# A change to a kernel

A Trainium2 kernel in Tile for eight cores. Each change is traced through the code before it is run; then its result is given, and at the end why.

## The inputs

From the reference program:

~~~python
kernel_name = 'mk_xattn_seq_d1_seqx_r4_6362f5'
~~~

The reference program's inputs, by name, type and shape, before any split over the cores:

~~~text
x: bfloat16 [16, 112, 320]
ctx_768: bfloat16 [16, 375, 192]
L0_xattn_n1_g: bfloat16 [320]
L0_xattn_n1_b: bfloat16 [320]
L0_xattn_q1: bfloat16 [320, 320]
L0_xattn_k1: bfloat16 [320, 320]
L0_xattn_v1: bfloat16 [320, 320]
L0_xattn_o1_w: bfloat16 [320, 320]
L0_xattn_o1_b: bfloat16 [320]
L0_xattn_n2_g: bfloat16 [320]
L0_xattn_n2_b: bfloat16 [320]
L0_xattn_q2: bfloat16 [320, 320]
L0_xattn_k2: bfloat16 [192, 320]
L0_xattn_v2: bfloat16 [192, 320]
L0_xattn_o2_w: bfloat16 [320, 320]
L0_xattn_o2_b: bfloat16 [320]
L0_xattn_n3_g: bfloat16 [320]
L0_xattn_n3_b: bfloat16 [320]
L0_xattn_ff_w1: bfloat16 [320, 2560]
L0_xattn_ff_b1: bfloat16 [2560]
L0_xattn_ff_w2: bfloat16 [1280, 320]
L0_xattn_ff_b2: bfloat16 [320]
~~~

## The kernel

This version passes the check below.

~~~python
import concourse.bass as bass
from concourse import mybir
from concourse.masks import make_identity
from concourse.kernels.custom_comms.mesh import tile_mesh_allgather_device
F32 = mybir.dt.float32
BF16 = mybir.dt.bfloat16
ALU = mybir.AluOpType
ACTF = mybir.ActivationFunctionType
N_CORES = 8
B = 2
T = 112
D = 320
H = 20
DH = 16
C = 192
J = 375
JC = 125
FF = 1280
EPS = 1e-5
SCALE = DH ** -0.5
S_LIMIT = 1e25
KS = 106
KN = 108
NG = 5
def input_shard_spec():
    ax = ("core_a", "core_b", "hbm")
    return {"x": (ax, None, None), "ctx_768": (ax, None, None)}
def head_of(g, a):
    if g < 2:
        return 8 * g + 2 * a
    if g < 4:
        return 8 * (g - 2) + 2 * a + 1
    return (16, 18, 17, 19)[a]
def kchunk_of(g):
    return (0, 1, 0, 1, 2)[g]
def kernel(tc, ins, outs):
    nc = tc.nc
    out = outs[0]
    p = "L0_xattn_"
    with tc.sbuf_pool(name="w", bufs=1) as wp, \
            tc.sbuf_pool(name="a", bufs=1) as ap_, \
            tc.sbuf_pool(name="rot", bufs=2) as rp, \
            tc.psum_pool(name="ps_s", bufs=2) as psS, \
            tc.psum_pool(name="ps_m", bufs=1) as psM:
        with tc.block(name="main", schedule_with_timeline_sim=True):
            def chunked(ap, n):
                return bass.AP(ap.tensor, ap.offset, [[n, KN], [KS * n, 3], [1, n]])
            def load_w(name, n):
                t = wp.tile([KN + 1, 3, n], BF16, name="w_" + name)
                nc.sync.dma_start(out=t[0:KN, :, :], in_=chunked(ins[p + name][:, :], n))
                return t
            def load_c(name):
                t = wp.tile([96, 2, D], BF16, name="w_" + name)
                nc.sync.dma_start(out=t[:], in_=ins[p + name].rearrange("(c k) n -> k c n", k=96))
                return t
            def row(name):
                return ins[p + name].rearrange("(o n) -> o n", o=1)
            xt = ap_.tile([T, B, D], BF16, name="xt")
            nc.sync.dma_start(out=xt[:], in_=ins["x"].rearrange("b t d -> t b d"))
            nc.scalar.preload_act_table(ACTF.Exp)
            warm_rhs = wp.tile([128, 512], BF16, name="warm_rhs")
            nc.vector.memset(warm_rhs[:].bitcast(F32), 0.0)
            vecA = wp.tile([2, D], BF16, name="vecA")
            vecB = wp.tile([4, D], BF16, name="vecB")
            for i, n in enumerate(["n1_g", "n1_b"]):
                nc.scalar.dma_start(out=vecA[i:i + 1, :], in_=row(n))
            ident = wp.tile([128, 128], BF16, name="ident")
            make_identity(nc, ident[:])
            mhalf = wp.tile([T, 1], F32, name="mhalf")
            nc.gpsimd.memset(mhalf[:], -0.5)
            ctx = ap_.tile([JC, B, 3, C], BF16, name="ctx")
            nc.sync.dma_start(out=ctx[:], in_=ins["ctx_768"].rearrange("b (j c) d -> j b c d", c=3))
            wk2 = load_c("k2")
            wq1 = load_w("q1", D)
            wk1 = load_w("k1", D)
            wv2 = load_c("v2")
            wv1 = load_w("v1", D)
            wo1 = load_w("o1_w", D)
            nc.sync.dma_start(out=wo1[KN:KN + 1, 2, :], in_=row("o1_b"))
            wq2 = load_w("q2", D)
            for i, n in enumerate(["n2_g", "n2_b", "n3_g", "n3_b"]):
                nc.sync.dma_start(out=vecB[i:i + 1, :], in_=row(n))
            wo2 = load_w("o2_w", D)
            nc.sync.dma_start(out=wo2[KN:KN + 1, 2, :], in_=row("o2_b"))
            w1 = load_w("ff_w1", 2 * FF)
            nc.sync.dma_start(out=w1[KN:KN + 1, 2, :], in_=row("ff_b1"))
            w2 = wp.tile([128, 10, D], BF16, name="w2")
            nc.sync.dma_start(out=w2[:], in_=ins[p + "ff_w2"].rearrange("(c k) n -> k c n", k=128))
            b2 = wp.tile([T, D], BF16, name="b2")
            nc.sync.dma_start(out=b2[:], in_=row("ff_b2").broadcast_to([T, D]))
            def q_weights(src, name, eng):
                t = wp.tile([KN, 3, NG, 128], BF16, name="qp_" + name)
                m = eng.memset(t[:].rearrange("p c g m -> p (c g m)").bitcast(F32), 0.0)
                if eng is nc.gpsimd:
                    later(m)
                tv = t[:].rearrange("p c g (m e d) -> p c (g m) e d", e=2, d=DH)
                sv = src[0:KN].rearrange("p c (m e d) -> p c m e d", e=2, d=DH)
                for e in range(2):
                    eng.tensor_copy(tv[:, :, 8 * e:8 * e + 8, e, :], sv[:, :, 0:8, e, :])
                    eng.tensor_copy(tv[:, :, 16 + 2 * e:18 + 2 * e, e, :], sv[:, :, 8:10, e, :])
                return t
            def k_weights(src, rows, nk, name, eng):
                t = wp.tile([rows, nk, 2, 64], BF16, name="kp_" + name)
                for e in range(2):
                    eng.tensor_copy(t[:, :, e, :], src[0:rows, :, 256:320])
                return t
            qx = []
            for b in range(B):
                t = ap_.tile([128, NG, 4, T], BF16, name="qx%d" % b)
                nc.gpsimd.memset(t[:].rearrange("p g a t -> p (g a t)").bitcast(F32), 0.0)
                qx.append(t)
            def queries(hT, b, wqp, q):
                for g0, g1 in ((0, 2), (2, NG)):
                    ps = psM.tile([128, 3, T], F32, name="psq", tag=("cw"[b] if g0 == 0 else "m%d" % b))
                    for g in range(g0, g1):
                        mm3(ps[:, g - g0, :], lambda c: wqp[:, c, g, :], lambda c: hT[0:KN, c, :])
                    nc.vector.tensor_copy(q[:, g0:g1, 0:T], ps[:, 0:g1 - g0, :])
                    for a in range(4):
                        r = slice(32 * a, 32 * a + 32)
                        nc.vector.tensor_copy(qx[b][r, g0:g1, a, :], q[r, g0:g1, 0:T])
            def load_gains(vec, n, name):
                gb = wp.tile([KN, 3, n], F32, name="gb" + name)
                psv = psM.tile([KN, 3, n], BF16, name="psv", tag="c")
                for c in range(3):
                    nc.tensor.transpose(psv[:, c, :], vec[:, KS * c:KS * c + KN], ident[0:n, 0:n])
                nc.vector.tensor_copy(gb[:], psv[:])
                nc.vector.memset(gb[0:2, 1:3, :], 0.0)
                return gb
            def warm(rhs, k, tag):
                ps = psM.tile([128, 512], F32, name="warm_ps", tag=tag)
                for _ in range(k):
                    nc.tensor.matmul(ps[:, 0:rhs.shape[1]], lhsT=warm_rhs[0:rhs.shape[0], 0:128], rhs=rhs, start=True,
                                     stop=True)
            last_ln1 = []
            def later(inst):
                tc.add_manual_dep(inst.ins, last_ln1[0].ins.name,
                                  mybir.DependencyInfo(mybir.DependencyClass.NoSync, mybir.DependencyReason.DATA),
                                  reason="pool order")
            def layernorm_T(src, gain, b, name, ones=False, hT=None):
                st = rp.tile([T, 6], F32, name="st_" + name, tag="st")
                mv = rp.tile([T, 2], F32, name="mv_" + name, tag="mv")
                rs = rp.tile([T, 1], F32, name="rs_" + name, tag="rs")
                xh = rp.tile([T, D], BF16, name="xh_" + name, tag="xh")
                if hT is None:
                    hT = ap_.tile([KN + 1, 3, T], BF16, name="hT_" + name)
                if ones:
                    nc.gpsimd.memset(hT[96:KN + 1, 2, :], 1.0)
                nc.vector.bn_stats(st[:], src)
                nc.vector.bn_aggr(mv[:], st[:])
                nc.vector.tensor_scalar_add(rs[:], mv[:, 1:2], EPS)
                pw = nc.gpsimd.tensor_tensor(rs[:], rs[:], mhalf[:], ALU.pow)
                if name == "l10":
                    last_ln1.append(pw)
                nc.vector.tensor_scalar(xh[:], src, mv[:, 0:1], rs[:], ALU.subtract, ALU.mult)
                pt = psM.tile([KN, 3, T], BF16, name="pt_" + name, tag="cw"[b])
                for c in range(3):
                    nc.tensor.transpose(pt[:, c, :], xh[:, KS * c:KS * c + KN], ident[0:T, 0:T])
                for c in range(3):
                    nc.vector.tensor_scalar(hT[0:KN, c, :], pt[:, c, :], gain[:, c, 0:1], gain[:, c, 1:2], ALU.mult, ALU.add)
                return hT
            def mm3(dst, lhs, rhs):
                for c in range(3):
                    nc.tensor.matmul(dst, lhsT=lhs(c), rhs=rhs(c), start=(c == 0), stop=(c == 2))
            def attn_out(O, b, wo, resid, name, rS):
                nc.vector.reciprocal(rS, O[0:T, :, DH])
                on = rp.tile([T, H, DH], BF16, name="on_" + name, tag="on")
                nc.vector.tensor_tensor(on[:], O[0:T, :, 0:DH], rS.unsqueeze(2).to_broadcast([T, H, DH]), ALU.mult)
                onf = on[:].rearrange("t h d -> t (h d)")
                pt = psM.tile([KN, 3, T], BF16, name="pto_" + name, tag="cw"[b])
                for c in range(3):
                    nc.tensor.transpose(pt[:, c, :], onf[:, KS * c:KS * c + KN], ident[0:T, 0:T])
                oT = oTs[name]
                nc.vector.tensor_copy(oT[0:KN, :, :], pt[:])
                po = psM.tile([T, D], F32, name="po_" + name, tag="m%d" % b)
                nc.tensor.matmul(po[:], lhsT=ident[0:T, 0:T], rhs=resid, start=True, stop=False)
                for c in range(3):
                    nc.tensor.matmul(po[:], lhsT=oT[0:KN + (c == 2), c, :], rhs=wo[0:KN + (c == 2), c, :],
                                     start=False, stop=(c == 2))
                return po
            warm(warm_rhs[:], 8, "w")
            gA = load_gains(vecA, 2, "A")
            h1 = [layernorm_T(xt[:, 0, :], gA[:, :, 0:2], 0, "l10")]
            wq1p = q_weights(wq1, "q1", nc.vector)
            wk1p = k_weights(wk1, KN, 3, "k1", nc.vector)
            P1 = ap_.tile([T, B, H, 128], BF16, name="P1")
            v1 = ap_.tile([T, B, H, DH + 1], BF16, name="v1")
            qk1 = []
            def project1(b):
                hT = h1[b]
                k = ap_.tile([128, 3 * T + 16], BF16, name="k1%d" % b)
                nc.gpsimd.memset(k[:, 3 * T:3 * T + 16], 0.0)
                q = ap_.tile([128, NG, 128], BF16, name="q1%d" % b)
                psk = psM.tile([128, 3, T], F32, name="psk", tag="m%d" % b)
                for i in range(3):
                    mm3(psk[:, i, :],
                        lambda c: (wk1[0:KN, c, 128 * i:128 * i + 128] if i < 2
                                   else wk1p[:, c, :, :].rearrange("p e m -> p (e m)")),
                        lambda c: hT[0:KN, c, :])
                nc.scalar.copy(k[:, 0:3 * T], psk[:].rearrange("p g t -> p (g t)"))
                queries(hT, b, wq1p, q)
                qk1.append((q, k))
            def scores1(b):
                k = qk1[b][1]
                for g0, gn in ((0, 2), (2, 2), (4, 1)):
                    S = psS.tile([128, 2, 512], F32, name="S", tag="S")
                    for i in range(gn):
                        ko = kchunk_of(g0 + i) * T
                        nc.tensor.matmul(S[:, i, 0:4 * T], lhsT=k[:, ko:ko + 128],
                                         rhs=qx[b][:, g0 + i, :, :].rearrange("p a t -> p (a t)"), start=True, stop=True)
                    nc.scalar.activation(P1[:, b, 4 * g0:4 * (g0 + gn), 0:T].rearrange("p (g a) t -> p g a t", a=4),
                                         S[0:T, 0:gn, 0:4 * T].rearrange("p g (a t) -> p g a t", t=T),
                                         ACTF.Exp, scale=SCALE)
            def values1(b):
                hT = h1[b]
                psc = psM.tile([T, D], F32, name="psc", tag="m%d" % b)
                mm3(psc[:], lambda c: hT[0:KN, c, :], lambda c: wv1[0:KN, c, :])
                nc.scalar.copy(v1[:, b, :, 0:DH], psc[:].rearrange("p (h d) -> p h d", d=DH))
            project1(0)
            h1.append(layernorm_T(xt[:, 1, :], gA[:, :, 0:2], 1, "l11"))
            wk2p = k_weights(wk2, 96, 2, "k2", nc.vector)
            ctxT = ap_.tile([96, 2, B, J], BF16, name="ctxT")
            k2T = ap_.tile([128, 3, B * J + 4], BF16, name="k2T")
            nc.gpsimd.memset(k2T[:, :, B * J:B * J + 4], 0.0)
            v2 = ap_.tile([JC, B, 3, H, DH + 1], BF16, name="v2")
            def ctx_t(b):
                pt = psS.tile([96, 2, 1024], BF16, name="pt_ctx", tag="S")
                ptv = pt[:, :, 0:768].rearrange("p c (j k) -> p c j k", j=3)
                for c in range(2):
                    for jc in range(3):
                        nc.tensor.transpose(ptv[:, c, jc, 0:JC], ctx[:, b, jc, 96 * c:96 * c + 96], ident[0:JC, 0:JC])
                for c in range(2):
                    nc.scalar.copy(ctxT[:, c, b, :].rearrange("p (c j) -> p c j", c=3), ptv[:, c, :, 0:JC])
            def k2_mm(dst, b, k):
                for c in range(2):
                    lhsT = (wk2[:, c, 128 * k:128 * k + 128] if k < 2
                            else wk2p[:, c, :, :].rearrange("p e m -> p (e m)"))
                    nc.tensor.matmul(dst, lhsT=lhsT, rhs=ctxT[:, c, b, :], start=(c == 0), stop=(c == 1))
            def v2_mm(dst, b, jc):
                for c in range(2):
                    nc.tensor.matmul(dst, lhsT=ctxT[:, c, b, jc * JC:(jc + 1) * JC], rhs=wv2[:, c, :],
                                     start=(c == 0), stop=(c == 1))
            def kv_01(b):
                ps = psS.tile([128, 2, 512], F32, name="ps_k2", tag="S")
                k2_mm(ps[:, 0, 0:J], b, 0)
                k2_mm(ps[:, 1, 0:J], b, 1)
                nc.scalar.copy(k2T[:, 0:2, b * J:(b + 1) * J], ps[:, :, 0:J])
            def kv_2v(b):
                ps = psS.tile([128, 2, 512], F32, name="ps_kv", tag="S")
                k2_mm(ps[:, 0, 0:J], b, 2)
                v2_mm(ps[0:JC, 1, 0:D], b, 0)
                nc.scalar.copy(k2T[:, 2, b * J:(b + 1) * J], ps[:, 0, 0:J])
                nc.scalar.copy(v2[:, b, 0, :, 0:DH], ps[0:JC, 1, 0:D].rearrange("p (h d) -> p h d", d=DH))
            def kv_v(b):
                ps = psS.tile([128, 2, 512], F32, name="ps_v2", tag="S")
                v2_mm(ps[0:JC, 0, 0:D], b, 1)
                v2_mm(ps[0:JC, 1, 0:D], b, 2)
                nc.scalar.copy(v2[:, b, 1:3, :, 0:DH], ps[0:JC, :, 0:D].rearrange("p c (h d) -> p c h d", d=DH))
            ctx_t(0)
            ctx_t(1)
            kv_01(0)
            scores1(0)
            project1(1)
            scores1(1)
            values1(0)
            values1(1)
            later(nc.gpsimd.memset(P1[:, :, :, T:128], 0.0))
            later(nc.gpsimd.memset(v1[:, :, :, DH:DH + 1], 1.0))
            later(nc.gpsimd.memset(v2[:, :, :, :, DH:DH + 1], 1.0))
            oTs = {}
            rS_all = ap_.tile([T, 2 * B, H], F32, name="rS_all")
            for n in ("10", "11", "20", "21"):
                t = ap_.tile([KN + 1, 3, T], BF16, name="oT" + n)
                nc.gpsimd.memset(t[96:KN + 1, 2, :], 1.0)
                oTs[n] = t
            wq2p = q_weights(wq2, "q2", nc.gpsimd)
            for w in (wo1, wo2):
                later(nc.gpsimd.memset(w[0:2, 1:3, :], 0.0))
            gB = load_gains(vecB, 4, "B")
            x1 = ap_.tile([T, B, D], BF16, name="x1")
            x2 = ap_.tile([T, D], F32, name="x2")
            for b in range(B):
                O = psM.tile([128, H, DH + 1], F32, name="O1", tag="m%d" % b)
                for blk in range(H):
                    h = head_of(blk // 4, blk % 4)
                    nc.tensor.matmul(O[:, h, :], lhsT=P1[:, b, blk, :], rhs=v1[:, b, h, :], start=True, stop=True)
                po = attn_out(O, b, wo1, xt[:, b, :], "1%d" % b, rS_all[:, b, :])
                hT = layernorm_T(po[:], gB[:, :, 0:2], b, "l2%d" % b)
                nc.scalar.copy(x1[:, b, :], po[:])
                queries(hT, b, wq2p, rp.tile([128, NG, 128], BF16, name="q2", tag="q2"))
            kv_2v(0)
            kv_v(0)
            kv_01(1)
            kv_2v(1)
            kv_v(1)
            P2 = ap_.tile([JC, B, 3 * NG, 4, 128], BF16, name="P2")
            later(nc.gpsimd.memset(P2[:, :, :, :, T:128], 0.0))
            for b in range(B):
                for u0 in range(0, 3 * NG, 2):
                    un = min(2, 3 * NG - u0)
                    S = psS.tile([128, 2, 512], F32, name="S", tag="S")
                    for i in range(un):
                        g, jc = divmod(u0 + i, 3)
                        ko = b * J + jc * JC
                        nc.tensor.matmul(S[:, i, 0:4 * T], lhsT=k2T[:, kchunk_of(g), ko:ko + 128],
                                         rhs=qx[b][:, g, :, :].rearrange("p a t -> p (a t)"), start=True, stop=True)
                    nc.scalar.activation(P2[:, b, u0:u0 + un, :, 0:T],
                                         S[0:JC, 0:un, 0:4 * T].rearrange("p u (a t) -> p u a t", t=T),
                                         ACTF.Exp, scale=SCALE)
            ys = [ap_.tile([T, D], BF16, name="y%d" % b) for b in range(B)]
            def ffn(hT, b, xb_b, name, spare_dve=False):
                u = ap_.tile([128, 10, T], BF16, name=name)
                for f0, fn in ((0, 4), (4, 4), (8, 2)):
                    F = psS.tile([128, 2, 512], F32, name="F", tag="S")
                    for (ai, off) in ((0, FF), (1, 0)):
                        for i in range(fn):
                            col = off + (f0 + i) * 128
                            mm3(F[:, ai, i * T:(i + 1) * T], lambda c: w1[0:KN + (c == 2), c, col:col + 128],
                                lambda c: hT[0:KN + (c == 2), c, :])
                    gl = rp.tile([128, 4 * T], BF16, name="gl", tag="gl")
                    n = fn * T
                    nc.scalar.activation(gl[:, 0:n], F[:, 0, 0:n], ACTF.Gelu)
                    av = F[:, 1, 0:n]
                    if spare_dve:
                        al = rp.tile([128, 4 * T], BF16, name="al", tag="al")
                        nc.scalar.copy(al[:, 0:n], av)
                        av = al[:, 0:n]
                    nc.vector.tensor_tensor(u[:, f0:f0 + fn, :].rearrange("p f t -> p (f t)"), av, gl[:, 0:n],
                                            ALU.mult)
                py = psM.tile([T, D], F32, name="py", tag="m%d" % b)
                for c in range(10):
                    nc.tensor.matmul(py[:], lhsT=u[:, c, :], rhs=w2[:, c, :], start=(c == 0), stop=(c == 9))
                nc.vector.tensor_tensor(ys[b][:], py[:], xb_b, ALU.add)
            xb = ap_.tile([T, B, D], F32, name="xb")
            ones = wp.tile([T, 1], BF16, name="ones")
            nc.gpsimd.memset(ones[:], 1.0)
            def check_denominators():
                rf = rS_all[:].rearrange("t n h -> t (n h)")
                clamped = ap_.tile([T, 2 * B * H], F32, name="clamped")
                nc.vector.tensor_scalar(clamped[:], rf, 1.0 / S_LIMIT, S_LIMIT, ALU.max, ALU.min)
                bad = ap_.tile([T, 2 * B * H], BF16, name="bad")
                nc.vector.tensor_tensor(bad[:], clamped[:], rf, ALU.not_equal)
                n_bad = psM.tile([1, 2 * B * H], F32, name="n_bad", tag="c")
                nc.tensor.matmul(n_bad[:], lhsT=ones[:], rhs=bad[:], start=True, stop=True)
                any_bad = ap_.tile([1, 1], mybir.dt.int32, name="any_bad")
                nc.vector.tensor_reduce(any_bad[:], n_bad[:], mybir.AxisListType.X, ALU.max)
                return any_bad
            h3 = []
            for b in range(B):
                O = psM.tile([128, H, DH + 1], F32, name="O2", tag="m%d" % b)
                for g in range(NG):
                    for a in range(4):
                        h = head_of(g, a)
                        for jc in range(3):
                            nc.tensor.matmul(O[:, h, :], lhsT=P2[:, b, 3 * g + jc, a, :], rhs=v2[:, b, jc, h, :],
                                             start=(jc == 0), stop=(jc == 2))
                po = attn_out(O, b, wo2, x1[:, b, :], "2%d" % b, rS_all[:, 2 + b, :])
                if b == 1:
                    any_bad = check_denominators()
                h3.append(layernorm_T(po[:], gB[:, :, 2:4], b, "l3%d" % b, ones=True))
                if b == 0:
                    nc.vector.tensor_tensor(xb[:, b, :], po[:], b2[:], ALU.add)
                else:
                    nc.scalar.copy(x2[:], po[:])
                    nc.gpsimd.tensor_tensor(xb[:, b, :], x2[:], b2[:], ALU.add)
            ffn(h3[0], 0, xb[:, 0, :], "u0", spare_dve=True)
            redo = nc.values_load(any_bad[0:1, 0:1])
        def attention_shifted(b, n, qT, kT, nj, vblk, name):
            O = psM.tile([128, H, DH + 1], F32, name="Of", tag="m%d" % b)
            for blk in range(H):
                g, a = blk // 4, blk % 4
                h = head_of(g, a)
                r = slice(32 * a, 32 * a + 32)
                sim = psS.tile([T, 512], F32, name="sim", tag="S")
                nc.tensor.matmul(sim[:, 0:n * nj], lhsT=qT(r, g), rhs=kT(r, g), start=True, stop=True)
                mx = rp.tile([T, 1], F32, name="mx", tag="mx")
                nc.vector.reduce_max(mx[:], sim[:, 0:n * nj], axis=mybir.AxisListType.X)
                nc.vector.tensor_scalar(mx[:], mx[:], -SCALE, None, ALU.mult)
                Pf = rp.tile([T, n, nj], BF16, name="Pf" + name, tag="Pf" + name)
                nc.scalar.activation(Pf[:].rearrange("t n j -> t (n j)"), sim[:, 0:n * nj], ACTF.Exp, bias=mx[:],
                                     scale=SCALE)
                ptP = psM.tile([nj, n, 128], BF16, name="ptP", tag="c")
                for jc in range(n):
                    nc.tensor.transpose(ptP[:, jc, 0:T], Pf[:, jc, :], ident[0:T, 0:T])
                PT = rp.tile([nj, n, 128], BF16, name="PT" + name, tag="PT" + name)
                nc.vector.memset(PT[:, :, T:128], 0.0)
                nc.vector.tensor_copy(PT[:, :, 0:T], ptP[:, :, 0:T])
                for jc in range(n):
                    nc.tensor.matmul(O[:, h, :], lhsT=PT[:, jc, :], rhs=vblk(jc, h), start=(jc == 0),
                                     stop=(jc == n - 1))
            return O
        with tc.If(redo > 0, preferred_fallthrough_block=False) as cmp:
            for b in range(B):
                rS = rp.tile([T, H], F32, name="rSf", tag="rSf")
                q, k = qk1[b]
                O = attention_shifted(b, 1, lambda r, g: q[r, g, 0:T],
                                      lambda r, g: k[r, kchunk_of(g) * T:(kchunk_of(g) + 1) * T], T,
                                      lambda jc, h: v1[:, b, h, :], "1")
                po = attn_out(O, b, wo1, xt[:, b, :], "1%d" % b, rS[:])
                hT = layernorm_T(po[:], gB[:, :, 0:2], b, "f2%d" % b)
                nc.vector.tensor_copy(x1[:, b, :], po[:])
                queries(hT, b, wq2p, rp.tile([128, NG, 128], BF16, name="q2", tag="q2"))
                rS = rp.tile([T, H], F32, name="rSf", tag="rSf")
                O = attention_shifted(b, 3, lambda r, g: qx[b][r, g, r.start // 32, :],
                                      lambda r, g: k2T[r, kchunk_of(g), b * J:(b + 1) * J], JC,
                                      lambda jc, h: v2[:, b, jc, h, :], "2")
                po = attn_out(O, b, wo2, x1[:, b, :], "2%d" % b, rS[:])
                hT = layernorm_T(po[:], gB[:, :, 2:4], b, "f3%d" % b, ones=True, hT=h3[b])
                nc.vector.tensor_tensor(xb[:, b, :], po[:], b2[:], ALU.add)
            ffn(h3[0], 0, xb[:, 0, :], "uf0")
            ffn(h3[1], 1, xb[:, 1, :], "uf1")
        first = ap_.tile([T, 1], F32, name="first")
        with cmp.Else():
            nc.vector.memset(first[:], 0.0)
            ffn(h3[1], 1, xb[:, 1, :], "u1")
        every = [ap_.tile([T, N_CORES, D], BF16, name="every%d" % b) for b in range(B)]
        out_v = out.rearrange("(r b) t d -> b t r d", b=B)
        with tc.collective(replica_groups=[list(range(N_CORES))], shared_outs=[e[:] for e in every], sems=B) as cc:
            for b in range(B):
                inc = cc.remote_dma_broadcast_einops(every[b][:], ys[b][:], remote_sem=cc.sems[b],
                                                     repeat="R p f -> S p R f")
                cc.wait_inc(cc.sems[b], inc, acquire=[every[b][:]])
                nc.sync.dma_start(out=out_v[b], in_=every[b][:])
~~~

## The check

Each version is built for the chip and then run in the instruction-level simulator with its race detector on. The run must end, and the outputs must be finite and agree with the reference within bounds. A version can fail by a data race, a semaphore race, a deadlock, NaN or inf, wrong values, a read of memory that it has not written, or a refusal by the build. The simulator fills memory that was never written with NaN and refuses most reads of bytes that still belong to an earlier tile. Tile gives a tile its slot at its first write; tiles of one tag take their slots in the order in which the code first writes them, while other ready work may be reordered; a deadlock over slots is found when the kernel is built.

## Change 1, to the kernel above

~~~diff
--- before.py
+++ after.py
@@ -147,8 +147,7 @@
                     nc.gpsimd.memset(hT[96:KN + 1, 2, :], 1.0)
                 nc.vector.bn_stats(st[:], src)
                 nc.vector.bn_aggr(mv[:], st[:])
-                nc.vector.tensor_scalar_add(rs[:], mv[:, 1:2], EPS)
-                pw = nc.gpsimd.tensor_tensor(rs[:], rs[:], mhalf[:], ALU.pow)
+                pw = nc.gpsimd.scalar_tensor_tensor(rs[:], mv[:, 1:2], EPS, mhalf[:], ALU.add, ALU.pow)
                 if name == "l10":
                     last_ln1.append(pw)
                 nc.vector.tensor_scalar(xh[:], src, mv[:, 0:1], rs[:], ALU.subtract, ALU.mult)
~~~

### Trace

1. The diff has one hunk, in `layernorm_T`. Two instructions, `nc.vector.tensor_scalar_add(rs[:], mv[:, 1:2], EPS)` on VectorE and `nc.gpsimd.tensor_tensor(rs[:], rs[:], mhalf[:], ALU.pow)` on GpSimd, become one GpSimd `scalar_tensor_tensor(rs[:], mv[:, 1:2], EPS, mhalf[:], ALU.add, ALU.pow)`. Buffers: `mv` [T, 2] F32 (tag "mv", 2 slots), `rs` [T, 1] F32 (tag "rs", 2 slots), `mhalf` [T, 1] F32. No PSUM bank, shape or index changes.

2. Arithmetic. The old pair gives rs = (var + EPS), then rs ** -0.5. The new call takes in0 = `mv[:, 1:2]`, scalar = EPS, in1 = `mhalf[:]`, op0 = add, op1 = pow: (in0 add EPS) pow in1 = (var + 1e-5) ** -0.5. Is the operand order of the second operation kept? In the old `tensor_tensor`, in0 was the base and in1 the exponent; the new form puts the intermediate first and `mhalf` second. For a variance of 1.0 both give 1.00001 ** -0.5 = 0.999995. The values match to fp32 rounding.

3. Memory legality. GpSimd has no access to PSUM, says the Trainium skill's PSUM page. `mv` and `rs` come from `rp`, the "rot" SBUF pool; `mhalf` comes from `wp`, also SBUF. `src` may be PSUM (`po[:]`), but only VectorE `bn_stats` and `tensor_scalar` read it. All operands start at partition 0, with 112 partitions and one F32 element each; `mv[:, 1:2]` starts 4 bytes into the tile, a multiple of the element size. The memory side closes.

4. Instruction legality. Is `scalar_tensor_tensor` an operation that GpSimd takes, with op1 = pow? The code elsewhere calls `tensor_tensor`, `tensor_copy` and `memset` on `nc.gpsimd`, with `tensor_tensor` at ALU.pow running there. No printed line issues `scalar_tensor_tensor` on any engine. The Trainium skill names `scalar_tensor_tensor` among the VectorE instructions whose SBUF inputs the compiler back end compares for start partition; here both inputs start at 0, so that comparison would be satisfied. Whether the Pool engine accepts the opcode the Trainium skill does not say. This remains an open risk of refusal by the build, without a line that shows it.

5. First reads. `mhalf` is written by `nc.gpsimd.memset(mhalf[:], -0.5)` before any layernorm. `mv` is written whole by `bn_aggr` on VectorE; the new GpSimd read of its column 1 follows across engines, and Tile tracks that read-after-write and emits the semaphore. `rs` previously got its first write from VectorE; it now gets it from the GpSimd instruction, which covers all [T, 1]. The `tensor_scalar` on VectorE then reads `rs` and `mv`, ordered by Tile.

6. Slots. Tags "st", "mv", "rs" and "xh" have two slots each. First writes of "rs" run l10, l11, l20, l21, l30, l31, f20 and so on, in code order, as before. For l20, third user, a slot must be free, such as l10's after its `tensor_scalar` into `xh`, a VectorE instruction long earlier; the writer now waiting is on GpSimd. Could a GpSimd wait close a cycle? The `mv` slot for l20 has the same last reader, l10's `tensor_scalar`, and its writer `bn_aggr` precedes. GpSimd therefore already depends on that event through `mv`. No new cycle appears. `mv` is now also read by GpSimd, but its final reader is still `tensor_scalar`, which waits on `rs`.

7. The manual edge. `later` uses `last_ln1[0].ins.name`; `last_ln1.append(pw)` needs `pw` to be a returned instruction with `.ins`. Memsets' results pass through `later` in the same way, so a builder call returns such an object; `pw` is still the l10 instruction on GpSimd. The first use of `later`, from `q_weights(wq2, "q2", nc.gpsimd)` or the P1 memset, comes after `layernorm_T(... "l10")` was traced. The NoSync edges stay on one engine and point backward in program order, so no cycle follows.

8. Pool neighbours. In l30 and l31 a memset of `hT[96:KN + 1, 2, :]` precedes on GpSimd; it shares no bytes with `mv`, `rs` or `mhalf`. The Q7 stale-read warning on the GPSIMD page concerns partitions a different core wrote; the new instruction reads and writes element for element in each core's own partitions, and `mv` comes from VectorE. The removed VectorE add took no wait that another instruction relied on: `pw` itself now waits for `bn_aggr`.

9. Weighing. Data, slots, order and values close. The riskiest new access is the GpSimd read of `mv[:, 1:2]`, closed by Tile's dependency on `bn_aggr(mv[:], st[:])`. The remaining exposure is a build refusal of this opcode on Pool, unsupported by any printed line. The forecast is a pass with that reservation.

Verdict before the run: it passes the check (chance of passing: 66 in 100).

### Result

The version was refused by the build.

~~~text
ValueError: I-184: Engine Pool is invalid for TensorScalarPtr instruction. Must be DVE. A scalar_tensor_tensor runs only on the Vector engine (DVE), and the compiler refuses the program. Use nc.vector.scalar_tensor_tensor
~~~

## Why change 1 failed

Another version passed the same check. Against the failing version:

~~~diff
--- before.py
+++ after.py
@@ -147,7 +147,8 @@
                     nc.gpsimd.memset(hT[96:KN + 1, 2, :], 1.0)
                 nc.vector.bn_stats(st[:], src)
                 nc.vector.bn_aggr(mv[:], st[:])
-                pw = nc.gpsimd.scalar_tensor_tensor(rs[:], mv[:, 1:2], EPS, mhalf[:], ALU.add, ALU.pow)
+                nc.vector.tensor_scalar_add(rs[:], mv[:, 1:2], EPS)
+                pw = nc.gpsimd.tensor_tensor(rs[:], rs[:], mhalf[:], ALU.pow)
                 if name == "l10":
                     last_ln1.append(pw)
                 nc.vector.tensor_scalar(xh[:], src, mv[:, 0:1], rs[:], ALU.subtract, ALU.mult)
@@ -323,8 +324,8 @@
                         al = rp.tile([128, 4 * T], BF16, name="al", tag="al")
                         nc.scalar.copy(al[:, 0:n], av)
                         av = al[:, 0:n]
-                    nc.vector.tensor_tensor(u[:, f0:f0 + fn, :].rearrange("p f t -> p (f t)"), av, gl[:, 0:n],
-                                            ALU.mult)
+                    (nc.gpsimd if spare_dve else nc.vector).tensor_tensor(
+                        u[:, f0:f0 + fn, :].rearrange("p f t -> p (f t)"), av, gl[:, 0:n], ALU.mult)
                 py = psM.tile([T, D], F32, name="py", tag="m%d" % b)
                 for c in range(10):
                     nc.tensor.matmul(py[:], lhsT=u[:, c, :], rhs=w2[:, c, :], start=(c == 0), stop=(c == 9))
~~~

The changed line is `pw = nc.gpsimd.scalar_tensor_tensor(rs[:], mv[:, 1:2], EPS, mhalf[:], ALU.add, ALU.pow)`. By the message, this call becomes a TensorScalarPtr instruction, and that instruction "Must be DVE"; the `nc.gpsimd` prefix put it on Pool. The build therefore refused the program at instruction I-184 before any simulation. No ordering, slot or value is involved: (var + EPS) to the power -0.5 is the same arithmetic as before, and all tensor operands are SBUF tiles.

The first hunk of the repair removes the fault by restoring the pair. `nc.vector.tensor_scalar_add(rs[:], mv[:, 1:2], EPS)` does the addition on the Vector engine, and `nc.gpsimd.tensor_tensor(rs[:], rs[:], mhalf[:], ALU.pow)` keeps only a two-tensor operation on Pool, a form the passing kernel already built with. This is a cure, since the illegal instruction is gone. The second hunk, which moves one multiply of `ffn` to Pool as a `tensor_tensor`, does not touch the fault. The rule comes from the message; the skill pages only hint at it, listing `scalar_tensor_tensor` among the instructions whose SBUF inputs are compared, under the Vector engine page, and never stating that Pool lacks it.

On a chip. The build refuses this version, so no program exists and nothing reaches a chip.

The trace in hindsight. Step 4 reached the right question, "Is `scalar_tensor_tensor` an operation that GpSimd takes, with op1 = pow?", and left it open. Step 9 then discounted it as "unsupported by any printed line" and forecast a pass. What was assumed is that an operation legal on Pool as `tensor_tensor` with pow stays legal when fused with a scalar add. The printed code gave the warning: Pool's arithmetic there is only `tensor_tensor`, and every `tensor_scalar` operation, `tensor_scalar_add` and `tensor_scalar` in this very function among them, is on `nc.vector`. The Vector engine page names `scalar_tensor_tensor`, while the GPSIMD page's measured operations do not. That is evidence rather than the rule itself, which the message supplies.

Step 8's phrase "The removed VectorE add took no wait that another instruction relied on" rests only on the remark that `pw` itself now waits for `bn_aggr`, and nothing in the result turns on it. The value, memory and slot steps (2, 3, 5, 6) are not contradicted; no run of this version tests them.

To carry over. When a change fuses operations into one instruction on another engine, check that this engine takes that instruction, not merely its ALU operations: here `scalar_tensor_tensor` is Vector-only although `tensor_tensor` with pow builds on Pool.
